# A change to a kernel

A Trainium2 kernel in raw Bass. Each change is traced through the code before it is run; then its result is given, and at the end why.

## The inputs

From the reference program:

~~~python
kernel_name = 'mk_perceiver_d4_seqx_r4_c803b6'
~~~

The reference program's inputs, by name, type and shape:

~~~text
x: float32 [2, 256, 256]
ctx_1024: float32 [2, 4096, 256]
L0_xattn_Wk: float32 [256, 256]
L0_xattn_Wv: float32 [256, 256]
L0_xattn_bv: float32 [256]
L0_xattn_Wq: float32 [256, 256]
L0_xattn_bq: float32 [256]
L0_xattn_Wo: float32 [256, 256]
L0_xattn_bo: float32 [256]
L0_attn_Wq: float32 [256, 256]
L0_attn_bq: float32 [256]
L0_attn_Wk: float32 [256, 256]
L0_attn_bk: float32 [256]
L0_attn_Wv: float32 [256, 256]
L0_attn_bv: float32 [256]
L0_attn_dist_emb: float32 [1023, 16]
L0_ffn_w_router: float32 [256, 8]
L0_ffn_w_up: float32 [7, 256, 1024]
L0_ffn_w_gate: float32 [7, 256, 1024]
L0_ffn_w_down: float32 [7, 1024, 256]
L0_ffn_ws_up: float32 [256, 1024]
L0_ffn_ws_gate: float32 [256, 1024]
L0_ffn_ws_down: float32 [1024, 256]
L1_xattn_ln_m_g: float32 [256]
L1_xattn_ln_m_b: float32 [256]
L1_xattn_ln_l_g: float32 [256]
L1_xattn_ln_l_b: float32 [256]
L1_xattn_Wq: float32 [256, 1024]
L1_xattn_Wkv: float32 [256, 2048]
L1_xattn_Wout: float32 [1024, 256]
L1_attn_Wq: float32 [256, 256]
L1_attn_Wk: float32 [256, 256]
L1_attn_Wv: float32 [256, 256]
L1_attn_Wo: float32 [256, 256]
L1_attn_Wbet: float32 [256, 16]
L1_attn_Wf: float32 [256, 16]
L1_attn_norm_w: float32 [256]
L1_ffn_Wg: float32 [256, 8]
L1_ffn_bg: float32 [8]
L1_ffn_W1: float32 [8, 256, 1024]
L1_ffn_b1: float32 [8, 1024]
L1_ffn_W2: float32 [8, 1024, 256]
L1_ffn_b2: float32 [8, 256]
L2_xattn_Wq: float32 [256, 256]
L2_xattn_bq: float32 [256]
L2_xattn_Wk: float32 [256, 256]
L2_xattn_bk: float32 [256]
L2_xattn_Wv: float32 [256, 256]
L2_xattn_bv: float32 [256]
L2_xattn_Wo: float32 [256, 256]
L2_xattn_bo: float32 [256]
L2_attn_ln1_g: float32 [256]
L2_attn_ln1_b: float32 [256]
L2_attn_Wqkv: float32 [256, 768]
L2_attn_bqkv: float32 [768]
L2_attn_Wo: float32 [256, 256]
L2_attn_bo: float32 [256]
L2_attn_ln2_g: float32 [256]
L2_attn_ln2_b: float32 [256]
L2_attn_W1: float32 [256, 1024]
L2_attn_b1: float32 [1024]
L2_attn_W2: float32 [1024, 256]
L2_attn_b2: float32 [256]
L2_ffn_expert_embeddings: float32 [8, 256]
L2_ffn_first_linear: float32 [8, 512, 256]
L2_ffn_second_linear: float32 [8, 256, 512]
L3_xattn_Wq: float32 [256, 256]
L3_xattn_bq: float32 [256]
L3_xattn_Wk: float32 [256, 256]
L3_xattn_bk: float32 [256]
L3_xattn_Wv: float32 [256, 256]
L3_xattn_bv: float32 [256]
L3_xattn_Wo: float32 [256, 256]
L3_xattn_bo: float32 [256]
L3_attn_W_in: float32 [1024, 256]
L3_attn_conv_w: float32 [512, 4]
L3_attn_conv_b: float32 [512]
L3_attn_W_x: float32 [96, 512]
L3_attn_W_dt: float32 [512, 64]
L3_attn_b_dt: float32 [512]
L3_attn_A_log: float32 [512, 16]
L3_attn_D_param: float32 [512]
L3_attn_W_out: float32 [256, 512]
L3_ffn_gate_w: float32 [16, 256]
L3_ffn_ws_in: float32 [256, 256]
L3_ffn_vs_in: float32 [256, 256]
L3_ffn_ws_out: float32 [256, 256]
L3_ffn_e_win: float32 [16, 256, 128]
L3_ffn_e_vin: float32 [16, 256, 128]
L3_ffn_e_wout: float32 [16, 128, 256]
~~~

## The kernel

This version passes the check below. Parts that the changes do not touch are left out, as marked.

~~~python
import itertools
from contextlib import ExitStack, contextmanager
import numpy as np
import concourse.bass as bass
from concourse import mybir
ALU = mybir.AluOpType
ACT = mybir.ActivationFunctionType
F32 = mybir.dt.float32
BF16 = mybir.dt.bfloat16
U32 = mybir.dt.uint32
AX = mybir.AxisListType.X
P = 128
# ... lines 13 to 16 left out
T = B * S
TT = T // P
# ... lines 19 to 35 stand in the diff
class Tensors:
    def __init__(self, nc):
        self.nc, self.held = nc, ExitStack()
    def __enter__(self):
        return self
    def __exit__(self, *said):
        return self.held.__exit__(*said)
# ... lines 43 to 49 stand in the diff
    with Tensors(nc) as t, stage(nc, name + "_load", name + "_stats", name + "_var", name + "_std", name + "_rstd", name + "_normed",
                                 name + "_turned") as (block, load, stats_done, var_done, std_done, rstd_done, normed, turned):
# ... lines 52 to 56 left out
        if dstT is not None:
            flip = t.ps(name + "_flip", [P, 2, KC, 512])
        if gain is not None:
            gb = t.sb(name + "_gb", [P, 2, KC])
            @block.sync
            def _(sp):
                sp.dma_start(gb[:, 0, :], gain).then_inc(load, 16)
                sp.dma_start(gb[:, 1, :], shift).then_inc(load, 16)
                if fetch is not None:
                    fetch(sp)
        elif fetch is not None:
            @block.sync
            def _(sp):
                fetch(sp)
# ... lines 71 to 86 left out
        def _(pe):
            if dstT is not None:
                for i in range(TT):
                    pe.wait_ge(normed, i + 1)
                    for c in range(KC):
                        m = nc.tensor.transpose(flip[:, i // HT, c, i % HT * P:(i % HT + 1) * P], dst[:, i, c * P:(c + 1) * P], k.ident[:, :])
                    m.then_inc(turned, 1)
# ... lines 94 to 109 left out
    held = Ahead(t, name, 1 + (bias is not None))
    held.w = t.sb(name + "_w", [P, chunks, D])
    held.b = t.sb(name + "_b", [P, D]) if bias is not None else None
# ... lines 113 to 116 left out
    held.issue = issue
    return held
def transpose_tokens(nc, k, src, dst, name, chunks=KC):
    with Tensors(nc) as t, stage(nc, name + "_turned", name + "_copied") as (block, turned, copied):
        flip = t.ps(name + "_flip", [P, 2, T])
        @block.tensor
        def _(pe):
            turn_chunks(nc, k, pe, src, flip, chunks, turned, copied)
        @block.scalar
        def _(act):
            copy_chunks(nc, act, flip, dst, chunks, turned, copied)
def turn_chunk(nc, k, pe, src, flip, c, turned, copied):
    if c >= 2:
        pe.wait_ge(copied, c - 1)
# ... lines 131 to 133 left out
def turn_chunks(nc, k, pe, src, flip, chunks, turned, copied):
    for c in range(chunks):
        turn_chunk(nc, k, pe, src, flip, c, turned, copied)
def copy_chunks(nc, act, flip, dst, chunks, turned, copied):
    for c in range(chunks):
# ... lines 139 to 145 stand in the diff
        srcT = t.sb(name + "_T", [P, chunks, T])
        flip = t.ps(name + "_flip", [P, 2, T])
        out = t.ps(name + "_o", [P, TT, 512])
        here, loads = (load, 16 + 16 * (bias is not None)) if held is None else (held.here, held.need)
        if held is None:
            @block.sync
            def _(sp):
                sp.dma_start(wt[:, :, :], w).then_inc(load, 16)
                if bias is not None:
                    sp.dma_start(br[:, :], bias).then_inc(load, 16)
        @block.tensor
        def _(pe):
            for c in range(chunks + 1):
                if c < chunks:
                    turn_chunk(nc, k, pe, src, flip, c, turned, copied)
                if c == 1:
                    pe.wait_ge(here, loads)
                if c >= 1:
                    pe.wait_ge(copied, c)
# ... lines 165 to 170 left out
        def _(act):
            copy_chunks(nc, act, flip, srcT, chunks, turned, copied)
        @block.vector
        def _(dve):
            if bias is not None:
                dve.wait_ge(here, loads)
                nc.vector.tensor_tensor(k.X[:, :, :], k.X[:, :, :], br[:, :].unsqueeze(1).broadcast_to([P, TT, D]), ALU.add).then_inc(summed, 1)
                dve.wait_ge(summed, 1)
            for i in range(TT):
# ... lines 180 to 186 stand in the diff
        here, loads = (load, 16 + 16 * (bias is not None)) if held is None else (held.here, held.need)
        if held is None:
            @block.sync
            def _(sp):
                sp.dma_start(wt[:, :, :], w).then_inc(load, 16)
                if bias is not None:
                    sp.dma_start(br[:, :], bias).then_inc(load, 16)
        @block.tensor
        def _(pe):
            pe.wait_ge(here, loads)
            for i in range(TT):
                for c in range(chunks):
                    m = nc.tensor.matmul(out[:, i, 0:D], srcT[:, c, i * P:(i + 1) * P], wt[:, c, :],
                                         start=(c == 0), stop=(c == chunks - 1))
                m.then_inc(mm, 1)
        @block.vector
        def _(dve):
            if bias is not None:
                dve.wait_ge(here, loads)
                for i in range(TT):
                    last = nc.vector.tensor_tensor(k.X[:, i, :], k.X[:, i, :], br[:, :], ALU.add)
                last.then_inc(summed, 1)
# ... lines 209 to 212 left out
def context_attention_one_head(nc, k, d):
# ... lines 214 to 220 left out
    with Tensors(nc) as t:
        w_load, more_load = t.sem("l0_w_load"), t.sem("l0_more_load")
        loads = [t.sem(f"l0_load{x}") for x in range(4)]
        rows_loads = [t.sem(f"l0_rows{x}") for x in range(4)]
# ... lines 225 to 235 left out
        with Tensors(nc) as u:
# ... lines 237 to 260 left out
            with Tensors(nc) as v, stage(nc, "l0q_mm", "l0q_ev", "l0q_spread", "l0q_vo_mm") as (block, mm, ev, spread, vo_mm):
# ... lines 262 to 264 left out
                def _(sp):
                    fetch_more(sp)
# ... lines 267 to 285 left out
                def _(pool):
                    nc.gpsimd.memset(V1[:, :, D:D + 1], 1.0)
                    for j in range(1, NB, 2):
                        pool.wait_ge(loads[j // (NB // 4)], 16)
                        nc.gpsimd.tensor_copy(cTb[:, :, j * 512:(j + 1) * 512], cT[:, 0, :, j * 512:(j + 1) * 512])
                @block.scalar
                def _(act):
                    act.wait_ge(w_load, 48)
                    for m in range(KC):
                        act.wait_ge(mm, m + 1)
                        nc.scalar.activation(qT[:, m, :], ps[:, m, :], ACT.Identity, bias=bq[:, m:m + 1]).then_inc(ev, 1)
                    for m in range(KC):
                        act.wait_ge(mm, KC + m + 1)
                        nc.scalar.copy(QK[:, m, :], ps[:, KC + m, :]).then_inc(ev, 1)
# ... lines 300 to 302 left out
                def _(dve):
                    for j in range(0, NB, 2):
                        dve.wait_ge(loads[j // (NB // 4)], 16)
                        nc.vector.tensor_copy(cTb[:, :, j * 512:(j + 1) * 512], cT[:, 0, :, j * 512:(j + 1) * 512])
                    for m in range(KC):
                        dve.wait_ge(ev, KC + m + 1)
                        nc.vector.tensor_copy(qkb[:, m, :], QK[:, m, :])
                    dve.wait_ge(more_load, 96)
                    for c in range(KC):
                        nc.vector.tensor_copy(bvs[:, c, :], bv[:, c:c + 1].broadcast_to([P, P])).then_inc(spread, 1)
# ... lines 313 to 319 stand in the diff
            pk = u.sb("l0_pk", [P, B, QT, NB])
# ... lines 321 to 334 left out
            def _(sp):
                def keep(b, q):
                    n = NB * b + q
                    sp.wait_ge(copied, KC * (n + 1))
                    sp.dma_start(k.normedT[b][:, :, q * 512:(q + 1) * 512], flat[:, n % 2, :, :]).then_inc(stored[n % 2], 16)
                for x in range(4):
                    sp.dma_start(V1[:, tiles[x], 0:D], d["ctx_rows"][0][:, tiles[x], :]).then_inc(rows_loads[x], 16)
# ... lines 342 to 357 left out
            def _(pool):
                pool.wait_ge(peaks, NP)
                for j in range(NB):
                    pool.wait_ge(loads[j // (NB // 4)], 32)
                    nc.gpsimd.tensor_copy(cTb[:, :, j * 512:(j + 1) * 512], cT[:, 1, :, j * 512:(j + 1) * 512]).then_inc(casts, 1)
# ... lines 363 to 522 left out
            def _(act):
                for c in range(KC):
                    act.wait_ge(turned, c + 1)
                    nc.scalar.copy(OT[:, c, :], flip[:, c, :]).then_inc(copied, 1)
            @block.vector
            def _(dve):
                nc.vector.tensor_tensor(k.X[:, :, :], k.X[:, :, :], bvo[:, :].unsqueeze(1).broadcast_to([P, TT, D]), ALU.add).then_inc(summed, 1)
                dve.wait_ge(summed, 1)
                for i in range(TT):
                    dve.wait_ge(mm, i + 1)
                    nc.vector.tensor_tensor(k.X[:, i, :], out[:, i, 0:D], k.X[:, i, :], ALU.add)
def linear_T(nc, k, srcT, dstT, w, name, bias=None, out_chunks=KC, in_chunks=KC):
    with Tensors(nc) as t, stage(nc, name + "_load", name + "_mm", name + "_ev") as (block, load, mm, ev):
        wt = t.sb(name + "_w", [P, in_chunks, out_chunks * P])
        bt = t.sb(name + "_b", [P, out_chunks])
        ps = t.ps(name + "_ps", [P, 2, T])
        loads = 16 + 16 * (bias is not None)
        @block.sync
        def _(sp):
            sp.dma_start(wt[:, :, :], w).then_inc(load, 16)
            if bias is not None:
                sp.dma_start(bt[:, :], bias).then_inc(load, 16)
# ... lines 545 to 555 left out
        def _(act):
            act.wait_ge(load, loads)
            for m in range(out_chunks):
                act.wait_ge(mm, m + 1)
                if bias is not None:
                    nc.scalar.activation(dstT[:, m, :], ps[:, m % 2, :], ACT.Identity, bias=bt[:, m:m + 1]).then_inc(ev, 1)
                else:
                    nc.scalar.copy(dstT[:, m, :], ps[:, m % 2, :]).then_inc(ev, 1)
# ... lines 564 to 571 left out
class NarrowContext:
    LAYERS = ("L2x", "L3x")
    CHUNK, CRING, SRING = 512, 4, 3
    NCH, PER = CTX // CHUNK, CHUNK // P
    PIECES = list(itertools.product(range(B), range(2), range(CTX // 512)))
    SEMS = "c_here0 c_here1 c_here2 c_here3 mm read1 read2 read3 v_mm v_ev part1 part2 out0 out1 out2 v_out0 v_out1 v_out2".split()
    def __init__(self, nc, k, d, t):
# ... lines 579 to 581 left out
        self.w_here = t.sem("n_w_here0"), t.sem("n_w_here1")
        k.keys, k.values = {}, {}
        for pre in self.LAYERS:
# ... lines 585 to 593 left out
        for l, pre in enumerate(self.LAYERS):
            sp.dma_start(self.bias[:, l, :], self.d[pre + "_b2"][0][:, 1, :]).then_inc(self.w_here[l], 16)
            sp.dma_start(self.w[:, l, :, :, :], self.d[pre + "_w3"][0][:, 1:3]).then_inc(self.w_here[l], 16)
def context_share(nc, k, d, cx, first, last, sems):
    (c_here0, c_here1, c_here2, c_here3, mm, read1, read2, read3, v_mm, v_ev, part1, part2, out0, out1, out2, v_out0, v_out1, v_out2) = sems
    c_here, outs, v_outs = (c_here0, c_here1, c_here2, c_here3), (out0, out1, out2), (v_out0, v_out1, v_out2)
    CRING, SRING, CHUNK, PER = cx.CRING, cx.SRING, cx.CHUNK, cx.PER
# ... lines 601 to 604 left out
        return sum(b for b, _, _ in mine[:q])
# ... lines 606 to 706 left out
def narrow_attention(nc, k, d, pre, KPd, Vd, OT):
# ... lines 708 to 716 left out
    NCH, PER = CTX // CHUNK, CHUNK // P
# ... lines 718 to 723 left out
    with Tensors(nc) as u, stage(nc, *[pre + "_" + n for n in names]) as (block, *sems):
# ... lines 725 to 729 left out
        bias = u.sb(pre + "_b", [P, KC])
# ... lines 731 to 814 left out
        def _(pool):
            nc.gpsimd.memset(vst[:, :, :, :, hd:VW], 1.0).then_inc(ones_in, 1)
            pool.wait_ge(ones_in, 1)
            nc.gpsimd.memset(KS[ONE:ONE + 1, 0, :, :], 1.0).then_inc(ones_rows, 1)
            pool.wait_ge(ones_rows, 1)
            nc.gpsimd.memset(KS[ONE:ONE + 1, 1, :, :], 1.0).then_inc(ones_rows, 1)
# ... lines 821 to 1060 left out
    for n, pre in (("L2_xattn_", "L2x"), ("L3_xattn_", "L3x")):
# ... lines 1062 to 1065 left out
def latent_attention(nc, k, d, pre, OT):
# ... lines 1067 to 1077 left out
    names = ("c_load0 c_load1 c_load2 c_load3 latents nt_here wq_load wk_load wv_load q_mm q_ev tile_mm tile_ev k_cast peaks peak_read peak rows row_in "
             "scored exps averaged sum_dve sum_pool den o_done chain").split()
    with Tensors(nc) as t:
# ... lines 1081 to 1086 left out
        with stage(nc, pre + "_fill", pre + "_fill1") as (block, _u, _v):
            @block.gpsimd
# ... lines 1089 to 1095 stand in the diff
                CL = CTX // 4
                w = u.sb(pre + "_w", [P, 3, KC, D])
# ... lines 1098 to 1326 left out
                def _(dve):
# ... lines 1328 to 1348 left out
                    def take_rows(g, m):
                        dve.wait_ge(rows, KC * g + m + 1)
                        for h in range(2):
                            row = slice(64 * h, 64 * h + 1)
# ... lines 1353 to 1403 left out
def experts(nc, k, pieces, name, n_experts, chunks, body, kind, weights, b1=None):
# ... lines 1405 to 1410 left out
    with nc.Fori(0, n_experts // body) as it, Tensors(nc) as t:
        with stage(nc, *[name + f"_load{i}" for i in range(PIECES)], name + "_w", name + "_in", name + "_act", name + "_hid",
# ... lines 1413 to 1431 left out
            def _(sp):
                if b1 is not None:
                    sp.dma_start(bt[:, :], b1[it]).then_inc(w_here, 16)
                for p in range(PIECES):
                    sp.dma_start(wt[:, p, :], pieces[it * PIECES + p]).then_inc(loads[p], 16)
            @block.gpsimd
            def _(pool):
                nc.gpsimd.tensor_copy(wi[:, :, :], weights[:, :, bass.ds(it * body, body)]).then_inc(w_here, 1)
# ... lines 1440 to 1484 left out
            def _(dve):
                dve.wait_ge(w_here, 17 if b1 is not None else 1)
# ... lines 1487 to 1504 left out
                    dve.wait_ge(added, TT * done)
# ... lines 1506 to 1512 stand in the diff
        ex = t.sb(name + "_ex", [P, TT, E])
# ... lines 1514 to 1524 left out
        here, LOADS = (loaded.here, loaded.loads) if K2 else (held.here, held.need)
        @block.tensor
        def _(pe):
            pe.wait_ge(here, LOADS)
# ... lines 1529 to 1545 left out
        def _(act):
            if kind == "sigmoid_top4":
                act.wait_ge(mm, 1)
                nc.scalar.activation(lg[:, :, :], ps[:, :, :], ACT.Sigmoid).then_inc(act_done, 1)
            else:
                act.wait_ge(shifted, 1)
                nc.scalar.activation(ex[:, :, :], ex[:, :, :], ACT.Exp).then_inc(act_done, 1)
# ... lines 1553 to 1631 left out
def layer0_ff(nc, k, d):
    E, CH, MT, RING = 8, 8, 10, 3
    PER = CH // 2
# ... lines 1635 to 1639 left out
    with Tensors(nc) as t:
# ... lines 1641 to 1645 left out
        small, cleared = t.sem(name + "_small"), t.sem(name + "_cleared")
        s_here = [t.sem(name + f"_s_here{p}") for p in range(PER)]
        with stage(nc, name + "_zero", name + "_pre1") as (block, zeroed, _v):
            @block.vector
            def _(dve):
                nc.vector.memset(zeros[:, :], 0.0).then_inc(zeroed, 1)
            @block.sync
            def _(sp):
                sp.dma_start(wr[:, :, :], d["f0r_wr"]).then_inc(small, 16)
                sp.dma_start(tri[:, :], d["tri_below"]).then_inc(small, 16)
                sp.dma_start(dump[:, :], d["f0_dump"]).then_inc(small, 16)
                for p in range(PER):
                    sp.dma_start(ws[:, p, :], d["f0_pieces"][(E - 1) * PER + p]).then_inc(s_here[p], 16)
                sp.wait_ge(zeroed, 1)
                sp.dma_start(xs[0:SLOTS].rearrange("(p j) f -> p (j f)", j=MT), zeros[:, :]).then_inc(cleared, 16)
# ... lines 1661 to 1667 stand in the diff
            t_here = (t_here0, t_here1, t_here2)
            wt = t.sb(name + "_wt", [P, RING * PER, PW])
# ... lines 1670 to 1726 left out
            def _(pool):
                pool.wait_ge(cleared, 16)
                pool.wait_ge(slots, 1)
                for i in range(TT):
                    pool.indirect_dma_start(xs, bass.IndirectOffsetOnAxis(to_slot[:, i:i + 1], 0), k.N[:, i, :], None).then_inc(moved, 16)
                pool.wait_ge(y_out, 16 * MT)
                for i in range(TT):
                    pool.indirect_dma_start(Z[:, i, :], None, ys, bass.IndirectOffsetOnAxis(of_slot[:, i:i + 1], 0)).then_inc(back, 16)
# ... lines 1735 to 1901 left out
def slot_loads(nc, t, d, name, E, kind):
    loaded = Kernel()
    loaded.wr = t.sb(name + "_wr", [P, KC, E])
    loaded.tri = t.sb(name + "_tri", [P, P])
    loaded.bg = t.sb(name + "_bg", [P, E])
    loaded.here = t.sem(name + "_here")
    loaded.loads = 32 + 16 * (kind == "capacity_slots")
# ... lines 1909 to 1913 left out
    loaded.issue = issue
    return loaded
def layer1_ff(nc, k, d):
    E, CH, CAP = 8, 8, -(-12 * T * 2 // 80)
    CW, TAIL = 160, 32
    RING, PER = 6, CH // 2
# ... lines 1920 to 1923 left out
    with Tensors(nc) as t:
        W = t.sb("f1_W", [P, TT, E])
        pos = t.sb("f1_pos", [P, TT, E])
        loaded = slot_loads(nc, t, d, "f1r", E, "capacity_slots")
# ... lines 1928 to 1931 left out
        pieces = [t.sem(name + f"_piece{e}") for e in range(E)]
        small, biased = t.sem(name + "_small"), t.sem(name + "_biased")
        def load_expert(sp, e):
            slot = slice(e % RING * PER, (e % RING + 1) * PER)
            sp.dma_start(wt[:, slot, :], d["f1_pieces"][e * PER:(e + 1) * PER].rearrange("x p w -> p x w")).then_inc(pieces[e], 16)
        with stage(nc, name + "_pre", name + "_pre1") as (block, _u, _v):
            @block.sync
            def _(sp):
                loaded.issue(sp)
                sp.dma_start(bt[:, :], d["f1_b1"]).then_inc(small, 16)
                sp.dma_start(iota[:, :], d["slot_iota"]).then_inc(small, 16)
                load_expert(sp, 0)
# ... lines 1944 to 1950 stand in the diff
            XT = t.sb(name + "_XT", [P, KC, E * CAP])
# ... lines 1952 to 1963 left out
            def _(sp):
                for e in range(1, RING):
                    load_expert(sp, e)
                sp.dma_start(Y[:, E:KT, :], d["f1_b2"]).then_inc(biased, 16)
                for e in range(RING, E):
                    sp.wait_ge(tail_mm, 1)
                    load_expert(sp, e)
# ... lines 1971 to 2124 left out
def layer2_ff(nc, k, d):
    E, CH, CAP = 8, 4, T // 8
    PER, PW, KT = CH // 2, 2 * (KC * P + D), E // 2
    name = "f2e"
    with Tensors(nc) as t:
        W = t.sb("f2_W", [P, TT, E])
        pos = t.sb("f2_pos", [P, TT, E])
        loaded = slot_loads(nc, t, d, "f2r", E, "capacity_tokens")
        wt = t.sb(name + "_wt", [P, E * PER, PW])
        iota = t.sb(name + "_iota", [P, CAP])
        pieces = [t.sem(name + f"_piece{e}") for e in range(E)]
        small = t.sem(name + "_small")
        def load_expert(sp, e):
            sp.dma_start(wt[:, e * PER:(e + 1) * PER, :],
                         d["f2_pieces"][e * PER:(e + 1) * PER].rearrange("x p w -> p x w")).then_inc(pieces[e], 16)
        with stage(nc, name + "_pre", name + "_pre1") as (block, _u, _v):
            @block.sync
            def _(sp):
                loaded.issue(sp)
                sp.dma_start(iota[:, :], d["slot_iota"][:, 0:CAP]).then_inc(small, 16)
                load_expert(sp, 0)
# ... lines 2146 to 2152 stand in the diff
            XT = t.sb(name + "_XT", [P, KC, E * CAP])
            hT = t.sb(name + "_h", [P, E, CH, CAP])
# ... lines 2155 to 2160 left out
            def _(sp):
                for e in range(1, E):
                    load_expert(sp, e)
            @block.gpsimd
            def _(pool):
                pool.wait_ge(marked, 1)
                nc.gpsimd.tensor_tensor(GW[:, :, :, :], G[:, :, :, :], W[:, :, :].unsqueeze(3).broadcast_to([P, TT, E, CAP]),
                                        ALU.mult).then_inc(weighted, 1)
            @block.tensor
            def _(pe):
                def up(e):
                    pe.wait_ge(pieces[e], 16)
# ... lines 2173 to 2252 left out
        held = Ahead(t, "f3r", 1)
        held.wr = t.sb("f3r_wr", [P, KC, 16])
# ... lines 2255 to 2260 left out
def expert_layouts(a, i, rows, cols, spread):
    def pieces(ins, w_out):
        e, _, h = ins[0].shape
# ... lines 2264 to 2288 left out
    a["f3_pieces"] = pieces([with_shared(i[n + "e_vin"], halves(i[n + "vs_in"])), with_shared(i[n + "e_win"], halves(i[n + "ws_in"]))],
# ... lines 2290 to 2293 left out
def latent_weights(t, d, pre):
    held = Kernel()
    held.w = t.sb(pre + "_w3", [P, 3, KC, D])
    held.bqk = t.sb(pre + "_bqk", [P, 2, KC])
    held.bv = t.sb(pre + "_bv", [P, D])
    held.loads = q_load, k_load, v_load = [t.sem(pre + "_" + n + "_load") for n in "qkv"]
# ... lines 2300 to 2305 left out
        sp.dma_start(held.bv[:, :], d[pre + "_bv"]).then_inc(v_load, 16)
# ... lines 2307 to 2313 stand in the diff
        psT = t.ps(pre + "_psT", [P, 2 * KC, T])
        psv = t.ps(pre + "_psv", [P, TT, 512])
        if fetch is not None:
            @block.sync
            def _(sp):
                fetch(sp)
        @block.tensor
        def _(pe):
            for n in range(2):
                pe.wait_ge(loads[n], 32)
                for m in range(KC):
# ... lines 2325 to 2327 left out
                    i.then_inc(qk_mm, 1)
            pe.wait_ge(v_load, 32)
            for i in range(TT):
                for c in range(KC):
                    m = nc.tensor.matmul(psv[:, i, 0:D], k.NT[:, c, i * P:(i + 1) * P], w[:, 2, c, :], start=(c == 0), stop=(c == KC - 1))
                m.then_inc(v_mm, 1)
        @block.scalar
        def _(act):
            for n, dst in enumerate((qT, kT)):
                act.wait_ge(loads[n], 32)
                for m in range(KC):
                    act.wait_ge(qk_mm, n * KC + m + 1)
                    nc.scalar.activation(dst[:, m, :], psT[:, n * KC + m, :], ACT.Identity, bias=bqk[:, n, m:m + 1])
        @block.vector
        def _(dve):
            nc.vector.memset(V[:, :, D:D + HD16], 0.0)
            dve.wait_ge(v_load, 32)
            for i in range(TT):
                dve.wait_ge(v_mm, i + 1)
                nc.vector.tensor_tensor(V[:, i, 0:D], psv[:, i, 0:D], bv[:, :], ALU.add)
def attention_tables(t, d, pre, relative):
    held = Ahead(t, pre + "_tables", 2)
    held.mask = t.sb(pre + "_mask", [P, HPC16])
    held.table = t.sb(pre + "_emb", [P, 2, 512]) if relative else t.sb(pre + "_causal", [P, QT, S])
    def issue(sp):
        sp.dma_start(held.mask[:, :], d["mask16"]).then_inc(held.here, 16)
        sp.dma_start(held.table[:, :, :], d["rel_emb" if relative else "causal"]).then_inc(held.here, 16)
    held.issue = issue
    return held
def self_attention(nc, k, d, pre, held, qT, kT, V, O, relative):
# ... lines 2358 to 2364 left out
    def where(n):
        b, n = divmod(n, NH)
        c, r = n // HPC, n % 2
# ... lines 2368 to 2374 stand in the diff
            qz = u.sb(pre + "_qz", [P, MR, S])
            load, mask = held.here, held.mask
# ... lines 2377 to 2619 left out
def layer0_self(nc, k, d):
    k.rel_scratch = nc.dram_tensor("offset_rows", (NH, 4, P, 3 * P), F32, kind="Internal").ap()
    with Tensors(nc) as t:
# ... lines 2623 to 2630 left out
def add_to(nc, dst, src, name):
    with stage(nc, name + "_unused", name + "_unused1") as (block, _u, _v):
        @block.vector
        def _(dve):
            nc.vector.tensor_tensor(dst[:, :, :], dst[:, :, :], src[:, :, :], ALU.add)
def rotation_ahead(t, d, name):
    held = Ahead(t, name, 2)
    held.rot = t.sb(name + "_r", [P, P])
    held.tab = t.sb(name + "_tab", [P, 2, T])
    def issue(sp):
        sp.dma_start(held.rot[:, :], d["rope_swap"]).then_inc(held.here, 16)
        sp.dma_start(held.tab[:, :, :], d["rope_tables"]).then_inc(held.here, 16)
# ... lines 2643 to 2649 stand in the diff
        @block.tensor
        def _(pe):
            pe.wait_ge(load, 32)
            for n, xT in enumerate(both):
                for c in range(KC):
                    nc.tensor.matmul(ps[:, n, c, :], rot[:, :], xT[:, c, :], start=True, stop=True).then_inc(mm, 1)
        @block.vector
        def _(dve):
            dve.wait_ge(load, 32)
            for n, xT in enumerate(both):
                for c in range(KC):
                    dve.wait_ge(mm, n * KC + c + 1)
                    nc.vector.tensor_tensor(tmp[:, n, c, :], ps[:, n, c, :], tab[:, 1, :], ALU.mult).then_inc(ca, 1)
                    nc.vector.tensor_tensor(xT[:, c, :], xT[:, c, :], tab[:, 0, :], ALU.mult).then_inc(cb, 1)
                for c in range(KC):
                    dve.wait_ge(ca, (n + 1) * KC)
                    dve.wait_ge(cb, (n + 1) * KC)
                    nc.vector.tensor_tensor(xT[:, c, :], xT[:, c, :], tmp[:, n, c, :], ALU.add)
def layer2_self(nc, k, d):
    with Tensors(nc) as t:
# ... lines 2670 to 2672 left out
            def _(dve):
                nc.vector.tensor_copy(X0[:, :, :], k.X[:, :, :])
        W = t.sb("s2_W", [P, TT, 1])
        b2 = t.sb("s2_b2", [P, D])
        b2_load = t.sem("s2_b2_load")
        with Tensors(nc) as u:
# ... lines 2679 to 2685 left out
            def fetch_more(sp):
                wo.issue(sp)
                sp.dma_start(b2[:, :], d["s2_b2"]).then_inc(b2_load, 16)
# ... lines 2689 to 2694 left out
            latent_projections(nc, k, d, "s2", weights, qT, kT, V, fetch=fetch_more)
            rotate(nc, k, turns, (qT, kT), "s2r")
# ... lines 2697 to 2703 stand in the diff
                dve.wait_ge(b2_load, 16)
                nc.vector.tensor_tensor(X0[:, :, :], X0[:, :, :], b2[:, :].unsqueeze(1).broadcast_to([P, TT, D]), ALU.add)
        experts(nc, k, d["s2_pieces"], "s2e", 1, 8, 1, "gelu_erf", W, b1=d["s2_b1"])
        add_to(nc, k.X, X0, "s2a")
def self_layouts(a, i, rows, cols, spread):
# ... lines 2709 to 2720 left out
    for x in "12":
        a["s2_g" + x], a["s2_h" + x] = cols(i[n + f"ln{x}_g"]), cols(i[n + f"ln{x}_b"])
# ... lines 2723 to 2748 left out
ROW = 3 * HD16 + C8
# ... lines 2750 to 2756 stand in the diff
        ga = t.sb("b_gates", [P, 2, NB, C8])
# ... lines 2758 to 2791 left out
        def _(pe):
            share.products(pe, cx.w_here)
        @block.gpsimd
        def _(pool):
            nc.gpsimd.memset(H[:, :, :, :], 0.0).then_inc(zeroed, 1)
            pool.wait_ge(load, 64)
            for s in range(C8):
                nc.gpsimd.tensor_tensor(qp[:, s, :, s:C8, :], Q[:, :, s:C8, :],
                                        K[:, :, s, :].unsqueeze(2).broadcast_to([P, NB, C8 - s, HD16]), ALU.mult).then_inc(prod, 1)
        @block.scalar
        def _(act):
            for n in range(share.turns):
                if n == share.turns // 2:
                    act.wait_ge(zeroed, 3)
                    nc.scalar.copy(pk[:, :, C8, 0:HD16], E[:, :, C8 - 1, 0].unsqueeze(2).broadcast_to([P, NB, HD16])).then_inc(done, 1)
                share.reads(act, n)
# ... lines 2808 to 2861 left out
        load = (load0, load1, load2, load3)
        share = context_share(nc, k, d, cx, first, last, shared)
        rows = t.sb("e_rows", [P, NB, C8 + 1, ROW])
# ... lines 2865 to 2900 left out
        def _(pe):
            share.products(pe)
# ... lines 2903 to 2956 left out
def layer1_self(nc, k, d):
    heads = nc.dram_tensor("delta_heads", (3, B, NH, S, HD16), F32, kind="Internal").ap()
    gates = nc.dram_tensor("delta_gates", (2, B, NH, S), F32, kind="Internal").ap()
    with Tensors(nc) as t:
# ... lines 2961 to 2964 left out
        load, nw_load = t.sem("d_load"), t.sem("g_load")
        cx = NarrowContext(nc, k, d, t)
        wo = projection_ahead(t, "dp", d, "d_wo")
        def fetch(sp):
# ... lines 2969 to 2975 stand in the diff
            v = u.sb("d_v", [P, TT, D])
# ... lines 2977 to 2982 left out
            def _(sp):
                cx.load_weights(sp)
                sp.dma_start(nw[:, :], d["d_norm_w"]).then_inc(nw_load, 16)
# ... lines 2986 to 3028 left out
            def _(dve):
# ... lines 3030 to 3040 left out
                dve.wait_ge(root, 1)
                nc.vector.reciprocal(nrm[:, :, :], nrm[:, :, :]).then_inc(root, 1)
                dve.wait_ge(root, 2)
# ... lines 3044 to 3049 left out
        with Tensors(nc) as u:
            cx.room(u)
            FIRST = 12
# ... lines 3053 to 3059 stand in the diff
            @block.tensor
            def _(pe):
                for i in range(QT):
                    for x in range(VL):
                        m = nc.tensor.transpose(ps[:, i, x, :], oA[:, i * P:(i + 1) * P, x], k.ident[:, :])
                    m.then_inc(turned, 1)
            @block.vector
            def _(dve):
                links = [0]
                def link(i):
                    links[0] += 1
                    i.then_inc(chain, 1)
                    dve.wait_ge(chain, links[0])
# ... lines 3073 to 3090 left out
            def _(act):
                act.wait_ge(root, 1)
                nc.scalar.activation(ms[:, :, :], ms[:, :, :], ACT.Sqrt).then_inc(root, 1)
        project_tokens(nc, k, O, None, "dp", held=wo)
def layer3_self(nc, k, d):
# ... lines 3096 to 3099 left out
    with Tensors(nc) as t:
# ... lines 3101 to 3110 left out
        in_load, dt_load = t.sem("m_in_load"), t.sem("m_dt_load")
        def fetch(sp):
            sp.dma_start(w[:, :, :], d["m_win"]).then_inc(in_load, 16)
# ... lines 3114 to 3120 stand in the diff
            @block.sync
            def _(sp):
                sp.dma_start(wx[:, :, :], d["m_wx"]).then_inc(dt_load, 16)
                sp.dma_start(wdt[:, :], d["m_wdt"]).then_inc(dt_load, 16)
                wo.issue(sp)
            @block.tensor
            def _(pe):
                pe.wait_ge(in_load, 48)
                for m in range(2 * DC):
                    if m >= 2:
                        pe.wait_ge(ev, m - 1)
                    for c in range(KC):
                        i = nc.tensor.matmul(ps[:, m % 2, :], w[:, c, m * P:(m + 1) * P], k.NT[:, c, :], start=(c == 0), stop=(c == KC - 1))
                    i.then_inc(mm, 1)
            @block.scalar
            def _(act):
                for m in range(2 * DC):
                    act.wait_ge(mm, m + 1)
                    if m < DC:
                        nc.scalar.copy(xp[:, m, :, KW - 1:KW - 1 + S], ps[:, m % 2, :].rearrange("p (b s) -> p b s", b=B)).then_inc(ev, 1)
                    else:
                        nc.scalar.activation(zs[:, m - DC, :], ps[:, m % 2, :], ACT.Silu).then_inc(ev, 1)
                        act.wait_ge(conv, KW * (m - DC + 1))
                        nc.scalar.activation(xc[:, m - DC, :], cv[:, (m - DC) % 2, :], ACT.Silu, bias=par[:, m - DC, 0:1]).then_inc(xc_done, 1)
                act.wait_ge(in_load, 48)
                nc.scalar.activation(A[:, :, :], A[:, :, :], ACT.Exp)
            @block.vector
            def _(dve):
                nc.vector.memset(xp[:, :, :, 0:KW - 1], 0.0).then_inc(zero, 1)
                dve.wait_ge(zero, 1)
                dve.wait_ge(in_load, 48)
                for m in range(DC):
                    dve.wait_ge(ev, m + 1)
                    if m >= 2:
                        dve.wait_ge(xc_done, m - 1)
                    o = cv[:, m % 2, :].rearrange("p (b s) -> p b s", b=B)
                    for j in range(KW):
                        tap = par[:, m, 3 + j:4 + j]
                        if j == 0:
                            i = nc.vector.tensor_scalar(o, xp[:, m, :, 0:S], tap, None, ALU.mult)
                        else:
# ... lines 3162 to 3168 stand in the diff
            inv = u.sb("n_inv", [P, DC, T])
            px = u.ps("n_px", [XD, T])
            pd = u.ps("n_pd", [P, DC, T])
            @block.tensor
            def _(pe):
                pe.wait_ge(dt_load, 32)
# ... lines 3175 to 3177 left out
                pe.wait_ge(ev, 1)
                for c in range(DC):
                    nc.tensor.matmul(pd[:, c, :], wdt[:, c * P:(c + 1) * P], dbl[0:R, :], start=True, stop=True).then_inc(dmm, 1)
            @block.scalar
            def _(act):
                act.wait_ge(mm, 1)
                nc.scalar.copy(dbl[:, :], px[:, :]).then_inc(ev, 1)
                act.wait_ge(pre, 2)
                nc.scalar.activation(e[:, :, :], e[:, :, :], ACT.Exp, scale=-1.0).then_inc(expd, 1)
                act.wait_ge(pre, 3)
                nc.scalar.activation(ln[:, :, :], w1[:, :, :], ACT.Ln).then_inc(expd, 1)
                act.wait_ge(expd, 2)
# ... lines 3190 to 3215 left out
        with Tensors(nc) as u, stage(nc, "o_dx", "o_rows", "o_crow", "o_abar", "o_seg", "o_bu", "o_scan", "o_prod", "o_sum", "o_chain") as (
# ... lines 3217 to 3268 left out
            def _(dve):
# ... lines 3270 to 3288 left out
                nc.vector.tensor_tensor(y[:, :, :], py[:, :, :], y[:, :, :], ALU.add).then_inc(chain, 1)
                dve.wait_ge(chain, DC + 1)
# ... lines 3291 to 3308 left out
class Kernel:
# ... lines 3310 to 3315 stand in the diff
        k.N = t.sb("N", [P, TT, D])
# ... lines 3317 to 3323 left out
        with stage(nc, "x_load", "unused") as (block, load, _unused):
            @block.sync
            def _(sp):
                sp.dma_start(k.X[:, :, :], d["x"]).then_inc(load, 16)
                sp.dma_start(k.ident[:, :], d["ident"]).then_inc(load, 16)
                sp.dma_start(k.iota[:, :], d["iota16"]).then_inc(load, 16)
                sp.dma_start(k.twos[:, :], d["twos"]).then_inc(load, 16)
                sp.wait_ge(load, 64)
            @block.gpsimd
            def _(pool):
                nc.gpsimd.memset(k.onesb[:, :], 1.0)
                nc.gpsimd.memset(k.ones[:, :], 1.0)
            @block.vector
            def _(dve):
                dve.wait_ge(load, 64)
                nc.vector.tensor_scalar(k.less[:, :], k.ident[:, :], -1.0, None, ALU.mult)
# ... lines 3340 to 3342 left out
        with stage(nc, "stored", "unused2") as (block, stored, _unused):
            @block.sync
# ... lines 3345 to 3350 stand in the diff
    def cols(v):
# ... lines 3352 to 3379 left out
~~~

## The check

Each version is built for the chip and then run in the instruction-level simulator with its race detector on. The run must end, and the outputs must be finite and agree with the reference within bounds. A version can fail by a data race, a semaphore race, a deadlock, NaN or inf, wrong values, a read of memory that it has not written, or a refusal by the build. The simulator fills memory that was never written with NaN and refuses most reads of bytes that still belong to an earlier tile. The race detector takes semaphore waits and drains, with what follows from them, as order. Queue order serves between TensorE's matmuls and transposes, except in the row-tile case below; on another engine it does not order a compute instruction's write after an earlier compute instruction's read, whatever the distance. It also counts as data races, when nothing orders them, two engines on one PSUM bank and 32-partition quadrant, reads included; two matmuls from different row tiles of one tiling mode into one bank and quadrant; and two Pool instructions in which different Q7 cores both read or both write the same 16 partitions, the cores being counted from each operand's start partition. A wait on an engine's compute instruction covers its earlier compute instructions. Most reads of SBUF or PSUM bytes last written under another tensor's name are refused, padding included.

## Change 1, to the kernel above

~~~diff
--- before.py
+++ after.py
@@ -19,17 +19,32 @@
 QT = S // P
 CTX = 4096
 NH = 16
+ROOM = 38
+NUMBERS = {}
+class Numbers:
+    def __init__(self, nc):
+        self.all = sorted(nc.free_semaphores)
+        assert self.all == list(range(self.all[0], self.all[0] + len(self.all)))
+        self.rows = self.all[0:ROOM], self.all[ROOM:2 * ROOM]
+        self.lasting = iter(self.all[2 * ROOM:])
+        self.stages = 0
 @contextmanager
-def stage(nc, *names, also=()):
+def stage(nc, *names, repeated=False):
+    numbers = NUMBERS["now"]
+    row = numbers.rows[numbers.stages % 2]
+    numbers.stages += 1
     with ExitStack() as held:
-        sems = [held.enter_context(nc.semaphore(n)) for n in names]
+        sems = [held.enter_context(nc.semaphore(n, num=row[i])) for i, n in enumerate(names)]
         with nc.Block(no_gpsimd_drain=True) as block:
             yield (block, *sems)
-        numbers = sorted(s.num for s in (*sems, *also))
-        starts = [n for n in numbers if n - 1 not in numbers]
-        runs = [range(n, next(m for m in range(n, n + len(numbers) + 1) if m not in numbers)) for n in starts]
-        for run in runs:
-            nc.all_engine_barrier(sems_to_clear=run)
+            @block.gpsimd
+            def _(pool):
+                pool.drain()
+        used = range(row[0], row[0] + len(names))
+        if repeated:
+            nc.all_engine_barrier(sems_to_clear=used)
+        else:
+            nc.gpsimd.sem_clear(used)
 class Ahead:
     def __init__(self, t, name, loads):
         self.here, self.need = t.sem(name + "_here"), 16 * loads
@@ -43,7 +58,7 @@
     def sb(self, name, shape, dt=F32):
         return self.held.enter_context(self.nc.sbuf_tensor(name, shape, dt))
     def sem(self, name):
-        return self.held.enter_context(self.nc.semaphore(name))
+        return self.held.enter_context(self.nc.semaphore(name, num=next(NUMBERS["now"].lasting)))
     def ps(self, name, shape, dt=F32):
         return self.held.enter_context(self.nc.psum_tensor(name, shape, dt))
 def layer_norm(nc, k, src, dst, name, dstT=None, gain=None, shift=None, eps=1e-5, fetch=None):
@@ -139,7 +154,7 @@
         act.wait_ge(turned, c + 1)
         nc.scalar.copy(dst[:, c, :], flip[:, c % 2, :]).then_inc(copied, 1)
 def project_tokens(nc, k, src, w, name, chunks=KC, bias=None, held=None):
-    with Tensors(nc) as t, stage(nc, name + "_load", name + "_turned", name + "_copied", name + "_mm", name + "_sum", also=() if held is None else (held.here,)) as (
+    with Tensors(nc) as t, stage(nc, name + "_load", name + "_turned", name + "_copied", name + "_mm", name + "_sum") as (
             block, load, turned, copied, mm, summed):
         wt = t.sb(name + "_w", [P, chunks, D]) if held is None else held.w
         br = t.sb(name + "_b", [P, D]) if held is None else held.b
@@ -180,7 +195,7 @@
                 dve.wait_ge(mm, i + 1)
                 nc.vector.tensor_tensor(k.X[:, i, :], out[:, i, 0:D], k.X[:, i, :], ALU.add)
 def project_residual(nc, k, srcT, w, name, chunks=KC, bias=None, held=None):
-    with Tensors(nc) as t, stage(nc, name + "_load", name + "_mm", name + "_sum", also=() if held is None else (held.here,)) as (block, load, mm, summed):
+    with Tensors(nc) as t, stage(nc, name + "_load", name + "_mm", name + "_sum") as (block, load, mm, summed):
         wt = t.sb(name + "_w", [P, chunks, D]) if held is None else held.w
         br = t.sb(name + "_b", [P, D]) if held is None else held.b
         out = t.ps(name + "_o", [P, TT, 512])
@@ -313,7 +328,7 @@
                     dve.wait_ge(vo_mm, 1)
                     nc.vector.tensor_tensor(bvo[:, :], pvo[:, KC, 0:D], bo[:, :], ALU.add)
         names = "casts peaks peak_read diag scored exps averaged divided normed stat var root rooted norm turned copied stored0 stored1".split()
-        with Tensors(nc) as u, stage(nc, *["l0_" + n for n in names], also=(w_load, more_load, *loads, *rows_loads)) as (block, *sems):
+        with Tensors(nc) as u, stage(nc, *["l0_" + n for n in names]) as (block, *sems):
             (casts, peaks, peak_read, diag, scored, exps, averaged, divided, normed, stat, var, root, rooted, norm, turned, copied,
              stored0, stored1) = sems
             stored = (stored0, stored1)
@@ -1089,7 +1104,7 @@
             def _(pool):
                 nc.gpsimd.memset(mrow[:, :, :, :], 0.0)
         with nc.Fori(0, B) as b:
-            with Tensors(nc) as u, stage(nc, *[pre + "_" + n for n in names]) as (block, *sems):
+            with Tensors(nc) as u, stage(nc, *[pre + "_" + n for n in names], repeated=True) as (block, *sems):
                 (c_load0, c_load1, c_load2, c_load3, latents, nt_here, wq_load, wk_load, wv_load, q_mm, q_ev, tile_mm, tile_ev, k_cast, peaks, peak_read, peak, rows, row_in,
                  scored, exps, averaged, sum_dve, sum_pool, den, o_done, chain) = sems
                 c_loads = (c_load0, c_load1, c_load2, c_load3)
@@ -1506,7 +1521,7 @@
                 add_expert(done)
 def route(nc, k, d, name, E, kind, W, capacity=0, pos=None, loaded=None, held=None):
     K2 = kind in ("capacity_slots", "capacity_tokens")
-    with Tensors(nc) as t, stage(nc, name + "_load", name + "_mm", name + "_chain", name + "_act", name + "_shifted", name + "_choices", also=() if held is None else (held.here,)) as (
+    with Tensors(nc) as t, stage(nc, name + "_load", name + "_mm", name + "_chain", name + "_act", name + "_shifted", name + "_choices") as (
             block, load, mm, chain, act_done, shifted, choices):
         wr = loaded.wr if K2 else held.wr
         lg = t.sb(name + "_lg", [P, TT, E])
@@ -1661,7 +1676,7 @@
         layer_norm(nc, k, k.X, k.N, "f0n", k.NT)
         names = ("routed ranked chain shifted exped choices slots tiles x_in0 x_in1 turned turn_ev t_here0 t_here1 t_here2 s_mm s_act s_hid "
                  "s_down s_added t_mm t_act t_hid t_down y_ev y_out").split()
-        with stage(nc, *[name + "_" + n for n in names], also=(small, cleared, k.moved, k.back, *s_here)) as (block, *sems):
+        with stage(nc, *[name + "_" + n for n in names]) as (block, *sems):
             (routed, ranked, chain, shifted, exped, choices, slots, tiles, x_in0, x_in1, turned, turn_ev, t_here0, t_here1, t_here2, s_mm, s_act, s_hid,
              s_down, s_added, t_mm, t_act, t_hid, t_down, y_ev, y_out) = sems
             moved, back = k.moved, k.back
@@ -1944,7 +1959,7 @@
         layer_norm(nc, k, k.X, k.N, "f1n", k.NT)
         route(nc, k, d, "f1r", E, "capacity_slots", W, capacity=CAP, pos=pos, loaded=loaded)
         names = "marked weighted gath gath_act gath_dve up_mm gelu down_mm tail_mm y_ev turned turn_ev out_mm".split()
-        with stage(nc, *[name + "_" + n for n in names], also=(loaded.here, *pieces, small, biased)) as (block, *sems):
+        with stage(nc, *[name + "_" + n for n in names]) as (block, *sems):
             (marked, weighted, gath, gath_act, gath_dve, up_mm, gelu, down_mm, tail_mm, y_ev, turned, turn_ev, out_mm) = sems
             G = t.sb(name + "_G", [P, TT, E, CW])
             GL = t.sb(name + "_GL", [P, TT, E, TAIL])
@@ -2146,7 +2161,7 @@
         layer_norm(nc, k, k.X, k.N, "f2n", k.NT)
         route(nc, k, d, "f2r", E, "capacity_tokens", W, capacity=CAP, pos=pos, loaded=loaded)
         names = "marked weighted gath gath_act gath_dve up_mm hid down_mm y_ev turned turn_ev out_mm".split()
-        with stage(nc, *[name + "_" + n for n in names], also=(loaded.here, *pieces, small)) as (block, *sems):
+        with stage(nc, *[name + "_" + n for n in names]) as (block, *sems):
             (marked, weighted, gath, gath_act, gath_dve, up_mm, hid, down_mm, y_ev, turned, turn_ev, out_mm) = sems
             G = t.sb(name + "_G", [P, TT, E, CAP])
             GW = t.sb(name + "_GW", [P, TT, E, CAP])
@@ -2307,7 +2322,7 @@
     held.issue = issue
     return held
 def latent_projections(nc, k, d, pre, held, qT, kT, V, fetch=None):
-    with Tensors(nc) as t, stage(nc, pre + "qk_mm", pre + "v_mm", also=held.loads) as (block, qk_mm, v_mm):
+    with Tensors(nc) as t, stage(nc, pre + "qk_mm", pre + "v_mm") as (block, qk_mm, v_mm):
         loads = held.loads
         v_load = loads[2]
         w, bqk, bv = held.w, held.bqk, held.bv
@@ -2368,7 +2383,7 @@
         return b, c * HPC + n % HPC // 2 + HPC // 2 * r, c, r
     with Tensors(nc) as u:
         names = "masked scaled_keys rel_dve rel_act rel out0 out1 out2 out3 add0 add1 add2 add3 add4 add5 add6 add7 scored summed peak expd turned pT_done av evicted flipped chain scaled added".split()
-        with stage(nc, *[pre + "_" + n for n in names], also=(held.here,)) as (block, *sems):
+        with stage(nc, *[pre + "_" + n for n in names]) as (block, *sems):
             (masked, scaled_keys, rel_dve, rel_act, rel, out0, out1, out2, out3, add0, add1, add2, add3, add4, add5, add6, add7, scored, summed, peak, expd, turned,
              pT_done, av, evicted, flipped, chain, scaled, added) = sems
             outs, adds = (out0, out1, out2, out3), (add0, add1, add2, add3, add4, add5, add6, add7)
@@ -2643,7 +2658,7 @@
     held.issue = issue
     return held
 def rotate(nc, k, held, both, name):
-    with Tensors(nc) as t, stage(nc, name + "_mm", name + "_a", name + "_b", also=(held.here,)) as (block, mm, ca, cb):
+    with Tensors(nc) as t, stage(nc, name + "_mm", name + "_a", name + "_b") as (block, mm, ca, cb):
         load, rot, tab = held.here, held.rot, held.tab
         tmp = t.sb(name + "_tmp", [P, 2, KC, T])
         ps = t.ps(name + "_ps", [P, 2, KC, T])
@@ -2697,7 +2712,7 @@
             self_attention(nc, k, d, "s2", tables, qT, kT, V, O, False)
             project_tokens(nc, k, O, None, "s2p", bias=True, held=wo)
         layer_norm(nc, k, k.X, k.N, "s2m", k.NT, gain=d["s2_g2"], shift=d["s2_h2"])
-        with stage(nc, "s2_b2_unused", "s2_b2_unused1", also=(b2_load,)) as (block, _u, _v):
+        with stage(nc, "s2_b2_unused", "s2_b2_unused1") as (block, _u, _v):
             @block.vector
             def _(dve):
                 nc.vector.memset(W[:, :, :], 1.0)
@@ -2750,7 +2765,7 @@
 def delta_blocks(nc, k, d, heads, gates, packed, own, cx, last):
     NB = GROUP // C8
     NG = S // GROUP
-    with Tensors(nc) as t, stage(nc, "b_load", "b_zero", "b_chain", "b_prod", "b_used", "b_done", "b_out", *["bn_" + n for n in cx.SEMS], also=cx.w_here) as (
+    with Tensors(nc) as t, stage(nc, "b_load", "b_zero", "b_chain", "b_prod", "b_used", "b_done", "b_out", *["bn_" + n for n in cx.SEMS]) as (
             block, load, zeroed, chain, prod, used, done, stored, *shared):
         share = context_share(nc, k, d, cx, 0, last, shared)
         qkv = t.sb("b_qkv", [P, 3, NB, C8, HD16])
@@ -2969,7 +2984,7 @@
             sp.dma_start(w[:, :, :, :], d["d_w3"]).then_inc(load, 16)
             sp.dma_start(wg[:, :, :], d["d_wg"]).then_inc(load, 16)
         layer_norm(nc, k, k.X, k.N, "dn", k.NT, fetch=fetch)
-        with Tensors(nc) as u, stage(nc, "d_mm", "d_gmm", "d_silu", "d_sq", "d_root", "d_gate", "d_ready", "d_vready", "d_out", also=(load,)) as (
+        with Tensors(nc) as u, stage(nc, "d_mm", "d_gmm", "d_silu", "d_sq", "d_root", "d_gate", "d_ready", "d_vready", "d_out") as (
                 block, mm, gmm, silu, sq, root, gate, ready, vready, stored):
             q = u.sb("d_q", [P, TT, D])
             kk = u.sb("d_k", [P, TT, D])
@@ -3053,7 +3068,7 @@
             delta_blocks(nc, k, d, heads, gates, packed, own, cx, FIRST)
             delta_chunks(nc, k, d, packed, own, oA, cx, FIRST, len(cx.PIECES))
         O = t.sb("d_O", [P, TT, D])
-        with Tensors(nc) as u, stage(nc, "g_turned", "g_copied", "g_chain", "g_root", also=(nw_load,)) as (block, turned, copied, chain, root):
+        with Tensors(nc) as u, stage(nc, "g_turned", "g_copied", "g_chain", "g_root") as (block, turned, copied, chain, root):
             sqr = u.sb("g_sq", [P, TT, D])
             ms = u.sb("g_ms", [P, TT, NH])
             ps = u.ps("g_ps", [P, QT, VL, P])
@@ -3114,7 +3129,7 @@
             sp.dma_start(par[:, :, :], d["m_par"]).then_inc(in_load, 16)
             sp.dma_start(A[:, :, :], d["m_A_log"]).then_inc(in_load, 16)
         layer_norm(nc, k, k.X, k.N, "mn", k.NT, fetch=fetch)
-        with Tensors(nc) as u, stage(nc, "m_mm", "m_ev", "m_zero", "m_conv", "m_xc_done", also=(in_load,)) as (block, mm, ev, zero, conv, xc_done):
+        with Tensors(nc) as u, stage(nc, "m_mm", "m_ev", "m_zero", "m_conv", "m_xc_done") as (block, mm, ev, zero, conv, xc_done):
             xp = u.sb("m_xp", [P, DC, B, KW - 1 + S])
             cv = u.sb("m_cv", [P, 2, T])
             ps = u.ps("m_ps", [P, 2, T])
@@ -3162,7 +3177,7 @@
                             i = nc.vector.scalar_tensor_tensor(o, xp[:, m, :, j:j + S], tap, o, ALU.mult, ALU.add)
                         i.then_inc(conv, 1)
                         dve.wait_ge(conv, KW * m + j + 1)
-        with Tensors(nc) as u, stage(nc, "n_mm", "n_ev", "n_dmm", "n_pre", "n_exp", "n_chain", also=(dt_load,)) as (block, mm, ev, dmm, pre, expd, chain):
+        with Tensors(nc) as u, stage(nc, "n_mm", "n_ev", "n_dmm", "n_pre", "n_exp", "n_chain") as (block, mm, ev, dmm, pre, expd, chain):
             e = u.sb("n_e", [P, DC, T])
             w1 = u.sb("n_w1", [P, DC, T])
             ln = u.sb("n_ln", [P, DC, T])
@@ -3310,6 +3325,7 @@
     pass
 def program(nc, d, out):
     k = Kernel()
+    NUMBERS["now"] = Numbers(nc)
     with Tensors(nc) as t:
         k.moved, k.back = t.sem("rows_moved"), t.sem("rows_back")
         k.X = t.sb("X", [P, TT, D])
@@ -3345,6 +3361,8 @@
             def _(sp):
                 sp.dma_start(out.rearrange("b (i p) f -> p (b i) f", p=P), k.X[:, :, :]).then_inc(stored, 16)
                 sp.wait_ge(stored, 16)
+    numbers = NUMBERS["now"].all
+    nc.all_engine_barrier(sems_to_clear=range(numbers[0], numbers[-1] + 1))
 def layouts(inp):
     def rows(w):
         return np.ascontiguousarray(np.asarray(w).reshape(-1, P, np.asarray(w).shape[-1]).transpose(1, 0, 2))
~~~

### Trace

1. The hunks, in order.
- `stage`: adds `ROOM = 38`, `NUMBERS` and `Numbers`. Semaphores get fixed numbers from one of two alternating rows. `also` goes and `repeated` comes. A `pool.drain()` is added in the block. The closing barrier with clear becomes `nc.gpsimd.sem_clear(used)` unless `repeated`.
- `Tensors.sem`: takes the next number of `lasting`.
- `project_tokens`, `project_residual`, layer 0 context, `route`, `layer0_ff`, `layer1_ff`, `layer2_ff`, `latent_projections`, `self_attention`, `rotate`, the `s2_b2` stage, `delta_blocks`, the `d_` and `g_` stages, and the `m_` and `n_` stages: `also=` is removed.
- `latent_attention`: `repeated=True`.
- `program`: creates `Numbers`, and ends with one barrier that clears every number.
No tile, bank, shape or index changes.

2. Row arithmetic. `self.rows = self.all[0:ROOM], self.all[ROOM:2 * ROOM]`: row 0 holds offsets 0..37, row 1 holds 38..75, and `lasting` starts at offset 76. A stage with more than 38 names would fail at `row[i]`. Printed counts: latent attention has 27 names (`c_load0` to `chain`); `self_attention` has 29; `delta_blocks` has 7 + 18 = 25; layer 0 context has 18; `layer0_ff` has 26. All fit. The name lists of `narrow_attention`, `delta_chunks` and most of `experts` are left out.

3. Can `lasting` run dry? The Trainium skill's overview gives 256 semaphores per core, of which some are reserved; `lasting` has what remains after those and the 76. Printed uses: `k.moved` and `k.back` 2; layer 0 context 2 + 4 + 4 = 10; `layer0_ff` 2 + 4 = 6; `layer1_ff` 1 + 8 + 2 = 11; `layer2_ff` 1 + 8 + 1 = 10; latent weights 3 per layer that uses them; `NarrowContext` 2; each `Ahead` 1; the `d_`, `g_`, `m_` and `b2` loads 5. The sum is some 50 to 70 with allowance for left-out lines. It likely fits.

4. Does a clear overlap a wait of its own stage? The clear stands after `with nc.Block(no_gpsimd_drain=True) as block:` closes. The question is whether leaving the block joins the engines. The flag names a drain belonging to the block's end, and the added `pool.drain()` supplies the one it omits. On that reading the other engines have finished their waits before Pool reaches `sem_clear`. The code of Block itself is not printed, so this rests on the flag's meaning.

5. Does a clear overlap the next use of the same row? Take consecutive stages n, n+1, n+2. Stage n uses row 0, and Pool clears row 0 after its block. Another engine may already be in stage n+1, but `row = numbers.rows[numbers.stages % 2]` gives it row 1, so its increments touch offsets 38 and up. Stage n+2 returns to row 0, and every engine enters it only after the end of block n+1. Pool reaches that end after its clear and its drain. The clear is therefore before the first new increment. The first two stages find their rows never used. This closes for straight-line code.

6. Can data cross the thinner boundary? Before, an extra barrier stood between stages; now only the block's end does. A Pool write in stage n, such as `nc.gpsimd.memset(mrow[:, :, :, :], 0.0)` in the fill stage, is read in the next stage. `pool.drain()` is the last Pool instruction in the block, and the skill's PSUM page says a drain waits for the engine to go fully idle. The Pool write is complete before the join.

7. The drain is registered by a second `@block.gpsimd` in stages that already have one, such as `layer2_ff`. Would it displace the first? The function parameter is the engine handle and the decorator emits instructions for that engine in order; the raw form in use gives no sign of a single slot. The builder's code is not printed, so a small doubt stays.

8. The removed `also` clears. A lasting number that was cleared mid-program and then counted afresh would now satisfy waits too early. `held.here` in `project_tokens` counts 16 or 32 from one `issue`; each `Ahead` is made with its own number. `cx.w_here` is waited in `delta_blocks` by `share.products(pe, cx.w_here)`; `delta_chunks` calls `share.products(pe)` without it. `k.moved` and `k.back` belong to the program, but the removed lists name them only in `layer0_ff`, and any second user would have had to clear them too. `pieces[e]` get one load each: 16. Every lasting number counts from zero once, and the final `sems_to_clear=range(numbers[0], numbers[-1] + 1)` resets it.

9. The prefetches cross stages: `load_expert(sp, 0)` in `f1e_pre` raises `pieces[0]` while later stages clear rows. Offsets 76 and up are outside `used`, so no DMA increment meets a row clear.

10. The loop `with nc.Fori(0, B) as b:` in `latent_attention`. The Python body is traced once, so every trip uses the same row, and the alternation of step 5 does not help. `if repeated: nc.all_engine_barrier(sems_to_clear=used)` keeps the old barrier there. The fill stage has the other row, and its clear precedes the end of trip 0's block, so the stage after the loop may use it. Closed.

11. The other loop: `with nc.Fori(0, n_experts // body) as it, Tensors(nc) as t:` in `experts` opens `stage(nc, *[name + f"_load{i}" ...` and no hunk gives it `repeated=True`. With two or more trips, trip 1's `sp.dma_start(wt[:, p, :], ...).then_inc(loads[p], 16)` raises the same number that Pool is clearing after trip 0, and nothing printed orders them. That would be a semaphore race, or a hang if an increment is lost. The trip count decides. For `experts(nc, k, d["s2_pieces"], "s2e", 1, 8, 1, ...)` it is 1 // 1 = 1: one trip, no reuse. The other call, for the `f3_pieces`, is left out, so its `body` is unknown. If all its experts go in one body the question closes there too; if not, it fails unless the loop's back edge joins the engines, which is not printed either.

12. A StopIteration or double allocation inside the loops? `t.sem` draws at trace time, once per traced body, and printed loops hold only `sb` and stage semaphores.

13. Weighing. The riskiest access is the unbarriered `sem_clear(used)` against the next increment of that number. In straight-line code `numbers.stages % 2` and the intervening block end order it; in latent attention `repeated` does. The `experts` loop is safe for the printed call and undecided for the left-out one. The printed lines show no certain fault, so the forecast is a pass, with a semaphore race in the `experts` loop as the main alternative.

Verdict before the run: it passes the check (chance of passing: 62 in 100).

### Result

The version passed the check. It also gave the right result on a Trainium2 chip.

## Why change 1 passed

A near version failed with a semaphore race:

~~~text
SemaphoreRace: SP (I-5180) increments semaphore 106:L1x_wq_load from 0 to 16 but is not ordered after Pool (I-10402), which cleared it: on hardware the increment may land before that and be discarded.
~~~

From that version to this one:

~~~diff
--- before.py
+++ after.py
@@ -30,5 +30,5 @@
         self.stages = 0
 @contextmanager
-def stage(nc, *names):
+def stage(nc, *names, repeated=False):
     numbers = NUMBERS["now"]
     row = numbers.rows[numbers.stages % 2]
@@ -41,5 +41,9 @@
             def _(pool):
                 pool.drain()
-        nc.gpsimd.sem_clear(range(row[0], row[0] + len(names)))
+        used = range(row[0], row[0] + len(names))
+        if repeated:
+            nc.all_engine_barrier(sems_to_clear=used)
+        else:
+            nc.gpsimd.sem_clear(used)
 class Ahead:
     def __init__(self, t, name, loads):
@@ -1101,5 +1105,5 @@
                 nc.gpsimd.memset(mrow[:, :, :, :], 0.0)
         with nc.Fori(0, B) as b:
-            with Tensors(nc) as u, stage(nc, *[pre + "_" + n for n in names]) as (block, *sems):
+            with Tensors(nc) as u, stage(nc, *[pre + "_" + n for n in names], repeated=True) as (block, *sems):
                 (c_load0, c_load1, c_load2, c_load3, latents, nt_here, wq_load, wk_load, wv_load, q_mm, q_ev, tile_mm, tile_ev, k_cast, peaks, peak_read, peak, rows, row_in,
                  scored, exps, averaged, sum_dve, sum_pool, den, o_done, chain) = sems
~~~

Except for the stage in latent attention's loop, the change replaces the barrier that clears after a stage by one `nc.gpsimd.sem_clear(used)`, which no other engine waits for. The danger is an increment of a number that Pool is still clearing. In straight-line code `row = numbers.rows[numbers.stages % 2]` keeps it right: the next stage counts on the other row, and the end of that stage's block lies between the clear and the row's next use.

`nc.Fori(0, B)` in latent attention defeats this. Its body is traced once, so each trip uses the same numbers. The near version ended that stage with the bare clear, and the message names the pair: SP's increment of `106:L1x_wq_load` from 0 to 16, not ordered after Pool's clear (I-10402). Likely this is a later trip's load of `wq` meeting the clear of the trip before. The passing version passes `repeated=True` there and ends the stage with `nc.all_engine_barrier(sems_to_clear=used)`, so SP cannot start the next trip before the clear.

The deciding rule comes from the message: an increment that follows a clear in the program must be ordered after that clear, or on hardware it may be discarded. Lasting semaphores leave the rows and are cleared once, at the end.

The trace in hindsight. The forecast was right. Step 10 decided it: one traced body, one row, and the barrier kept by `repeated=True`; step 5 gave the straight-line half. Steps 2 and 3 rested on left-out name lists and an estimate of `lasting`, steps 4 and 7 on the unseen code of the block, and step 8 on unseen users of `k.moved` and `k.back`. The pass settles that the names and numbers fit, that a second `@block.gpsimd` is accepted, and, in the simulator, that the `experts` loop of step 11 raises no race. Its second call's trip count is not printed, so why that loop is safe stays open.

To carry over. When a barrier after a stage gives way to alternating semaphore rows and a bare clear, check each stage inside a device loop: its body is traced once, so every trip reuses one row and needs the clear ordered before the next trip's first increment.
